# A change to a kernel

A Trainium2 kernel in raw Bass. Each change is traced through the code before it is run; then its result is given, and at the end why.

## The inputs

From the reference program:

~~~python
kernel_name = 'mk_flamingo_gated_d1_seqx_r4_c52ec3'
~~~

The reference program's inputs, by name, type and shape:

~~~text
x: float32 [32, 128, 256]
ctx_1024: float32 [32, 128, 256]
g_xattn: float32 [1]
g_ffn: float32 [1]
L0_xattn_wq_w: float32 [256, 256]
L0_xattn_wq_b: float32 [256]
L0_xattn_wk_w: float32 [256, 256]
L0_xattn_wk_b: float32 [256]
L0_xattn_wv_w: float32 [256, 256]
L0_xattn_wv_b: float32 [256]
L0_xattn_fo_w: float32 [256, 256]
L0_xattn_fo_b: float32 [256]
L0_ffn_weight: float32 [256, 256]
~~~

## The kernel

This version passes the check below. Parts that the changes do not touch are left out, as marked.

~~~python
from contextlib import ExitStack
import concourse.bass as bass
from concourse import mybir
F32 = mybir.dt.float32
F32R = mybir.dt.float32r
ALU = mybir.AluOpType
ACT = mybir.ActivationFunctionType
AX_X = mybir.AxisListType.X
P = 128
HEADS = 16
GROUP = 4
MASKED = -1e30
LN_EPS = 1e-5
TERNARY_EPS = 1e-5
LAG = dict(ln1=0, turn=1, project=5, score=13, value=14, out=20, x1t=21, ffn=21)
CHUNKS = ((0, 1), (2, 3), (4,), (5,))
FIRST = LAG["score"]
AHEAD = 3
C_AHEAD = 2
SLOTS = 26
def gated_block(nc, x, ctx, g_xattn, g_ffn, wq, bq, wk, bk, wv, bv, wo, bo, wf, out, q_dram, k_dram, v_dram,
                attn_dram):
    B, L, D = x.shape
    HD = D // HEADS
    KC = D // P
    NT = B
    NG = NT // GROUP
    N = GROUP * L
    SQ = 4
    R = N // 8
    HV = HD + 1
    assert L == P and D == KC * P and HD == 16 and HEADS == 16 and NT % GROUP == 0 and R == 64
    STEPS = NT + LAG["ffn"]
    OPENED = FIRST - LAG["turn"]
    with ExitStack() as es:
        def sb(name, shape, dt=F32):
            return es.enter_context(nc.sbuf_tensor(name, shape, dt))
        def ps(name):
            return es.enter_context(nc.psum_tensor(name, [P, 512], F32))
        def sem(name):
            return es.enter_context(nc.semaphore(name))
        def sems(name, n):
            return [sem(f"{name}{i}") for i in range(n)]
# ... lines 44 to 46 left out
        xc_t = sb("xc_t", [P, 2, 2, 2 * KC, N], F32R)
# ... lines 48 to 84 left out
        gates_t = sb("gates_t", [P, 2])
        scal = sb("scal", [P, 8])
        p_tr = ps("p_tr")
        p_proj = [ps("p_proj0"), ps("p_proj1")]
        p_score = ps("p_score")
        p_tx = ps("p_tx")
        p_value = ps("p_value")
        p_out = ps("p_out")
        p_ffn = ps("p_ffn")
        p_turn, p_x1t = p_tx[:, 0:256], p_tx[:, 256:512]
        w_loaded = sems("w_loaded", 5)
        bias_loaded = [sem("k_bias_loaded"), sem("v_bias_loaded"), sem("q_bias_loaded")]
        gates_loaded = sem("gates_loaded")
        x_loaded = sems("x_loaded", 8)
        c_loaded = sems("c_loaded", 4)
        y_stored = sems("y_stored", 4)
        nat_written = [sem("k_written"), sem("v_written"), sem("q_written")]
# ... lines 102 to 110 left out
        const_ready = sem("const_ready")
        ones_ready = sem("ones_ready")
        q_bias_scaled = sem("q_bias_scaled")
        is_low_ready = sem("is_low_ready")
# ... lines 115 to 118 left out
        w_hi = sem("w_hi")
        abs_summed = sem("abs_summed")
        abs_total = sem("abs_total")
        setup_chain = sem("setup_chain")
        w_ready = sem("w_ready")
        wf_ready = sem("wf_ready")
# ... lines 125 to 138 left out
        wt_ready = sem("wt_ready")
        wt_meant = sem("wt_meant")
        xn_ready = sem("xn_ready")
        bias_added = sem("bias_added")
        xc_turned = sem("xc_turned")
        xc_hi = sem("xc_hi")
        xc_lo = sem("xc_lo")
        projected = sem("projected")
        nat_ready = sem("nat_ready")
        scored = sem("scored")
        max_done = sem("max_done")
        shift_done = sem("shift_done")
        probs_turned = sem("probs_turned")
# ... lines 152 to 167 left out
        wo_raw = attn_in[:, 0, 1, :].rearrange("p (c d) -> p c d", c=KC)
        w_bank = [p_out, p_ffn, p_value, p_out, p_ffn]
        bo_row = attn
        mean_row = attn_in[:, 1, 0, 0:P]
        ones_f = shifted[:, 0, 0:P]
        q_scale = float(HD) ** -0.5
        KINDS = ((wk_t, 1.0, KC, True), (wv_t, 1.0, KC, False), (wq_t, q_scale, 0, True))
        PAIRS = (("c", 0), ("c", 2), ("x", 0), ("x", 2), ("c", 4), ("c", 6), ("x", 4), ("x", 6))
        def pair_bank(j):
            return p_score if j % 2 else p_tr
        def tr_bank(t):
            return {9: p_tx, 10: p_value}.get(t, p_tr)
        def turns(t):
            return {0: 3, 1: 3, 2: 4, 3: 4, 4: 7, 5: 7, 6: 8, 7: 8}.get(t, t + 1)
        def c_turns(t):
            return {0: 1, 1: 1, 2: 2, 3: 2, 4: 5, 5: 5, 6: 6, 7: 6}.get(t, t + 1)
        def head_minor(w):
            return w.rearrange("p (c i d) -> p c d i", c=KC, i=HEADS)
        def scratch(dram, g):
            if dram is attn_dram:
                return dram[g:g + 1, :, :].rearrange("a p m -> (a p m)")
            n = NT // 2 // NG
            return dram[n * g:n * g + n, :, :, :].rearrange("a m p r -> (a m p r)")
        def chunk_rows(dram, g, c):
            return scratch(dram, g).rearrange("(k c p r) -> c p k r", k=8, c=KC, r=R)[c, :, :, :]
        def class_rows(dram, g, first, n):
            return scratch(dram, g).rearrange("(n f) -> n f", n=P)[first:first + n, :]
        def at(s, stage):
            n = s - LAG[stage]
            return n if 0 <= n < NT else None
        def begun(s, stage):
            return max(0, min(NT, s - LAG[stage] + 1))
        block = es.enter_context(nc.Block())
        @block.sync
        def _(sp):
            def load_x(t):
                if t >= 8:
                    sp.wait_ge(xn_ready, t - 7)
                if t >= SLOTS:
                    sp.wait_ge(y_stored[(t - SLOTS) % 4], 16 * ((t - SLOTS) // 4 + 1))
                sp.dma_start(x_all[:, t % SLOTS, :], x[t, :, :]).then_inc(x_loaded[t % 8], 16)
            def load_c(t):
                if t >= 4:
                    sp.wait_ge(xc_turned, c_turns(t - 4))
                sp.dma_start(c_in[:, t % 4, :], ctx[t, :, :]).then_inc(c_loaded[t % 4], 16)
            def load_weight(i):
                sp.dma_start(w_raw[i], weights[i].rearrange("(c p) d -> p c d", p=P)).then_inc(w_loaded[i], 16)
            def load_bias(i):
                for c in range(KC):
# ... lines 217 to 221 left out
                    sp.dma_start(bias_col[:, KC * i + c:KC * i + c + 1], col,
                                 allow_slow_non_contiguous=True).then_inc(bias_loaded[i], 16)
            def load_gates():
                sp.dma_start(bo_row[:, :], bo.rearrange("(a d) -> a d", a=1).to_broadcast([P, D])
                             ).then_inc(gates_loaded, 16)
                for i, g in enumerate((g_xattn, g_ffn)):
                    sp.dma_start(gates[:, i:i + 1],
                                 g.rearrange("(a d) -> a d", a=1).to_broadcast([P, 1])).then_inc(gates_loaded, 16)
            def read_q(g):
                sp.wait_ge(nat_written[2], 32 * (g + 1))
                if g >= 2:
                    sp.wait_ge(scored, GROUP * (g - 1))
                else:
                    sp.wait_ge(q_zeroed, g + 1)
                for a in range(2):
                    sp.dma_start(q_z[64 * a:64 * a + 64, g % 2, a, :, :].rearrange("p i r -> p (i r)"),
                                 class_rows(q_dram, g, 64 * a, 64)).then_inc(q_stacked[g % 2], 16)
            def read_k(g):
                sp.wait_ge(nat_written[0], 32 * (g + 1))
                if g >= 2:
                    sp.wait_ge(scored, GROUP * (g - 1))
                else:
                    sp.wait_ge(k_zeroed[g], 2)
                for b in range(GROUP):
                    for a in range(2):
                        h = 64 * a + 16 * b
                        sp.dma_start(k_z[h:h + 16, g % 2, b, :, :].rearrange("p i r -> p (i r)"),
                                     class_rows(k_dram, g, h, 16)).then_inc(k_stacked[g % 2], 16)
            def read_v(g):
                sp.wait_ge(nat_written[1], 32 * (g + 1))
                if g >= 2:
                    sp.wait_ge(value_done, GROUP * (g - 1))
                else:
                    sp.wait_ge(v_zeroed[g], 2)
                for b in range(GROUP):
                    sp.dma_start(v_z[32 * b:32 * b + 32, g % 2, b, 0:HD, :].rearrange("p d r -> p (d r)"),
                                 class_rows(v_dram, g, 32 * b, 32)).then_inc(v_stacked[g % 2], 16)
            def write_attn(g):
                sp.wait_ge(attn_turned, GROUP * (g + 1))
                sp.dma_start(attn_dram[g, :, :], attn_t[:, g % 2, :, :].rearrange("p i r -> p (i r)")
                             ).then_inc(attn_written, 16)
# ... lines 263 to 269 left out
            def store(f):
                sp.wait_ge(y_ready, f + 1)
                sp.dma_start(out[f, :, :], x_all[:, f % SLOTS, :]).then_inc(y_stored[f % 4], 16)
            def step(s):
                a = s - LAG["value"]
                if a >= GROUP and a % GROUP == 0 and a // GROUP <= NG:
                    read_attn(a // GROUP - 1)
                if AHEAD <= s + AHEAD < NT:
                    load_x(s + AHEAD)
                if AHEAD <= s + C_AHEAD < NT:
                    load_c(s + C_AHEAD)
                f = at(s - 1, "ffn")
                if f is not None:
                    store(f)
                n = s - LAG["project"]
                if s == FIRST + 2:
                    read_v(1)
                if n >= 2 * GROUP and n % GROUP == 3 and n // GROUP < NG:
                    read_k(n // GROUP)
                if n >= 3 * GROUP and n % GROUP == 0 and n // GROUP <= NG:
                    read_v(n // GROUP - 1)
                    read_q(n // GROUP - 1)
                if 0 <= a < NT and a % GROUP == GROUP - 1:
                    write_attn(a // GROUP)
            load_c(1)
            load_weight(0)
            load_c(3)
            load_x(1)
            load_x(3)
            load_weight(1)
            load_weight(2)
            load_bias(0)
            for t in range(4, 8):
                load_x(t)
            load_c(4)
            load_c(5)
            load_bias(1)
            load_bias(2)
            load_c(6)
            load_c(7)
            load_weight(3)
            load_weight(4)
            load_gates()
            for t in range(8, 12):
                load_x(t)
            read_k(0)
            load_c(8)
            load_c(9)
            load_c(10)
            load_c(11)
            load_x(12)
            read_v(0)
            read_q(0)
            for t in range(13, FIRST + AHEAD):
                load_x(t)
            read_k(1)
            load_c(12)
            load_c(13)
            load_c(14)
            read_q(1)
            for s in range(FIRST, STEPS + 1):
                step(s)
            for i in range(4):
                sp.wait_ge(y_stored[i], 16 * (NT // 4))
        @block.gpsimd
        def _(pool):
# ... lines 336 to 347 left out
            def fill_q(slot):
                pool.memset(q_z[:, slot, :, :, :], 0.0).then_inc(q_zeroed, 1)
            def fill_k(slot, half):
                pool.memset(k_z[:, slot, 2 * half:2 * half + 2, :, :], 0.0).then_inc(k_zeroed[slot], 1)
            def fill_v(slot, half):
                pool.memset(v_z[:, slot, 2 * half:2 * half + 2, :, :], 0.0).then_inc(v_zeroed[slot], 1)
            def order_wo():
                pool.wait_ge(w_loaded[3], 16)
                nc.gpsimd.tensor_copy(wo_raw.rearrange("p c (d i) -> p c d i", i=HEADS),
                                      w_raw[3].rearrange("p c (i d) -> p c d i", i=HEADS)).then_inc(wo_ordered, 1)
            def spreads1(t, n):
                i = t % 8
                pool.wait_ge(mv1_done, t + n)
                nc.gpsimd.tensor_scalar(var1[:, i:i + n], mv1[:, i:i + n, 1], LN_EPS, None, ALU.add
                                        ).then_inc(var1_done, n)
                pool.wait_ge(var1_done, t + n)
                nc.gpsimd.tensor_tensor(rstd1[:, i:i + n], var1[:, i:i + n], neg_half[:, 0:n], ALU.pow
                                        ).then_inc(rstd1_done, n)
                pool.wait_ge(rstd1_done, t + n)
                if n == 1:
                    nc.gpsimd.tensor_scalar(base1[:, i:i + 1], mv1[:, i, 0:1], rstd1[:, i:i + 1], -1.0, ALU.mult,
                                            ALU.mult).then_inc(base1_done, 1)
                else:
                    nc.gpsimd.tensor_tensor(mr1[:, i:i + n], mv1[:, i:i + n, 0], rstd1[:, i:i + n], ALU.mult
                                            ).then_inc(mr1_done, n)
                    pool.wait_ge(mr1_done, t + n)
                    nc.gpsimd.tensor_scalar(base1[:, i:i + n], mr1[:, i:i + n], -1.0, None, ALU.mult
                                            ).then_inc(base1_done, n)
            def normal1(t):
                i = t % 8
                pool.wait_ge(x_loaded[t % 8], 16 * (t // 8 + 1))
                if t >= 4:
                    pool.wait_ge(xc_turned, turns(t - 4))
                pool.wait_ge(base1_done, t + 1)
                nc.gpsimd.tensor_scalar(xn[:, t % 4, :], x_all[:, t % SLOTS, :], rstd1[:, i:i + 1], base1[:, i:i + 1],
                                        ALU.mult, ALU.add).then_inc(xn_ready, 1)
            def gains2(o):
                i = o % 2
# ... lines 386 to 390 left out
                if o == 0:
                    pool.wait_ge(setup_chain, 4)
                if o >= 2:
                    pool.wait_ge(y_ready, o - 1)
# ... lines 395 to 397 left out
            def add_bias(o):
                if o == 0:
                    pool.wait_ge(bo_ready, 1)
                pool.wait_ge(xn_ready, o + 1)
                nc.gpsimd.tensor_tensor(x_all[:, o % SLOTS, :], x_all[:, o % SLOTS, :], bo_gated[:, :], ALU.add
                                        ).then_inc(bias_added, 1)
            def step(s):
                t = at(s, "ln1")
                if t is not None:
                    spreads1(t, 1)
                    normal1(t)
                o = at(s, "out")
                if o is not None:
                    gains2(o)
                o = s + 5 - LAG["out"]
                if 0 <= o < NT:
                    add_bias(o)
                if FIRST <= s < FIRST + 2:
                    fill_v(1, s - FIRST)
            fill_k(0, 0)
            fill_k(0, 1)
            fill_q(0)
            fill_q(1)
            spreads1(0, 4)
            for t in range(4):
                normal1(t)
            fill_k(1, 0)
            order_wo()
            spreads1(4, 4)
            for t in range(4, 8):
                normal1(t)
            fill_k(1, 1)
            spreads1(8, 4)
            for t in range(8, 12):
                normal1(t)
            spreads1(12, 1)
            normal1(12)
            for s in range(FIRST, STEPS):
                step(s)
        @block.scalar
        def _(act):
            def load_c(t):
                act.dma_start(c_in[:, t, :], ctx[t, :, :]).then_inc(c_loaded[t], 16)
            def load_x(t):
                act.dma_start(x_all[:, t, :], x[t, :, :]).then_inc(x_loaded[t], 16)
            def weight_hi(i):
                w, scale, _, minor = KINDS[i]
                act.wait_ge(w_transposed, i + 1)
                src = w_bank[i][:, :]
                to = w[:, 0, :, :].rearrange("p c d -> p (c d)")
                if minor:
                    src = head_minor(src)
                    to = to.rearrange("p (c d i) -> p c d i", c=KC, i=HEADS)
                act.activation(to, src, ACT.Copy, scale=scale).then_inc(w_hi, 1)
            def weights_of():
                act.wait_ge(w_transposed, 4)
                act.activation(wo_t[:, :], w_bank[3][:, :], ACT.Copy).then_inc(w_hi, 1)
                act.wait_ge(w_loaded[4], 16)
                act.activation(wt[:, :],
                               w_raw[4].rearrange("p c d -> p (c d)"), ACT.Abs,
                               accum_out=scal[:, 0:1]).then_inc(abs_summed, 1)
            def gates_of():
                act.wait_ge(gates_loaded, 48)
                act.activation(gates_t[:, :], gates[:, :], ACT.Tanh).then_inc(gates_tanh, 1)
                act.wait_ge(gates_tanh, 1)
                act.activation(bo_gated[:, :], bo_row[:, :], ACT.Copy, scale=gates_t[:, 0:1]).then_inc(bo_ready, 1)
            def write_chunk(g, c):
                act.wait_ge(nat_ready, 6 * g + c + 1)
                act.dma_start(chunk_rows((k_dram, v_dram, q_dram)[c // KC], g, c % KC),
                              nat[:, c, :].rearrange("p (k r) -> p k r", r=R)).then_inc(nat_written[c // KC], 16)
            def keep_chunk(g, c):
                i = 6 * g + c
                act.wait_ge(projected, i + 1)
                if g == 0:
                    if c // KC < 2:
                        act.wait_ge(bias_loaded[c // KC], 16 * KC)
                    else:
                        act.wait_ge(q_bias_scaled, 1)
                if g > 0:
                    act.wait_ge(nat_written[c // KC], 32 * g)
                src, to = p_proj[i % 2][:, :], nat[:, c, :]
                if KINDS[c // KC][3]:
                    src = src.rearrange("p (q h y) -> p h q y", q=SQ, h=8)
                    to = to.rearrange("p (h q y) -> p h q y", q=SQ, h=8)
                else:
                    src = src.rearrange("p (w h y) -> p h w y", w=8, h=8)
                    to = to.rearrange("p (h w y) -> p h w y", w=8, h=8)
                act.activation(to, src, ACT.Identity, bias=bias_col[:, c:c + 1]).then_inc(nat_ready, 1)
                write_chunk(g, c)
            def pair_hi(j):
                what, t = PAIRS[j]
                b = 0 if what == "x" else KC
                act.wait_ge(xc_turned, j + 1)
                to = xc_t[:, t // GROUP, 0, b:b + KC, t % GROUP * L:t % GROUP * L + 2 * L]
                act.activation(to.rearrange("p k (t l) -> p k t l", t=2),
                               pair_bank(j)[:, :].rearrange("p (t k l) -> p k t l", t=2, k=KC), ACT.Copy
                               ).then_inc(xc_hi, 1)
            def tile_hi(t):
                g, o = t // GROUP, t % GROUP * L
                act.wait_ge(xc_turned, t + 1)
                if g >= 2:
                    act.wait_ge(projected, 6 * (g - 1))
                act.activation(xc_t[:, g % 2, 0, :, o:o + L], tr_bank(t)[:, :].rearrange("p (b l) -> p b l", b=2 * KC),
                               ACT.Copy).then_inc(xc_hi, 1)
            def step(s):
                o = at(s, "x1t")
                if o is not None:
                    act.wait_ge(x1_turned, o + 1)
                    if o >= 2:
                        act.wait_ge(ffn_done, o - 1)
                    act.activation(x1_t[:, o % 2, 0, :], p_x1t, ACT.Copy).then_inc(x1_hi, 1)
                t = at(s, "turn")
                if t is not None:
                    tile_hi(t)
                n = at(s, "project")
                chunks = () if n is None else CHUNKS[n % GROUP]
                e = at(s, "score")
                if e is not None:
                    act.wait_ge(probs_turned, e + 1)
                    if e == 0:
                        act.wait_ge(masks_ready, 2)
                    if e >= 2:
                        act.wait_ge(value_done, e - 1)
                    for half in range(2):
                        act.activation(probs_t[:, e % 2, :, half, :],
                                       p_turn.rearrange("p (k i) -> p k i", i=HEADS), ACT.Exp,
                                       bias=half_bias[:, half:half + 1]).then_inc(exp_done, 1)
                for c in chunks:
                    keep_chunk(n // GROUP, c)
            for t in (0, 2):
                load_c(t)
            for t in (0, 2):
                load_x(t)
            act.wait_ge(ones_ready, 1)
            act.activation(scal[:, 7:8], ones_f[:, 0:1], ACT.Copy).then_inc(warmed, 1)
            pair_hi(0)
            weight_hi(0)
            pair_hi(1)
            weight_hi(1)
            keep_chunk(0, 0)
            keep_chunk(0, 1)
            weight_hi(2)
            pair_hi(2)
            pair_hi(3)
            keep_chunk(0, 2)
            keep_chunk(0, 3)
            pair_hi(4)
            keep_chunk(0, 4)
            pair_hi(5)
            keep_chunk(0, 5)
            keep_chunk(1, 0)
            pair_hi(6)
            keep_chunk(1, 1)
            pair_hi(7)
            keep_chunk(1, 2)
            weights_of()
            keep_chunk(1, 3)
            tile_hi(8)
            keep_chunk(1, 4)
            tile_hi(9)
            keep_chunk(1, 5)
            tile_hi(10)
            tile_hi(11)
            gates_of()
            for s in range(FIRST, STEPS):
                step(s)
        @block.vector
        def _(dve):
            def fill_v(slot, half):
                dve.memset(v_z[:, slot, 2 * half:2 * half + 2, :, :], 0.0).then_inc(v_zeroed[slot], 1)
            def ones_v(slot):
                dve.wait_ge(v_zeroed[slot], 2)
                for b in range(GROUP):
                    dve.memset(v_z[32 * b:32 * b + 32, slot, b, HD, :], 1.0).then_inc(v_ones[slot], 1)
            def weight_lo(i):
                w, scale, _, minor = KINDS[i]
                dve.wait_ge(w_hi, i + 1)
                for kc in range(KC):
                    src = w_bank[i][:, kc * D:kc * D + D]
                    hi, lo = w[:, 0, kc, :], w[:, 1, kc, :]
                    if minor:
                        src = src.rearrange("p (i d) -> p d i", i=HEADS)
                        hi, lo = (v.rearrange("p (d i) -> p d i", i=HEADS) for v in (hi, lo))
                    dve.scalar_tensor_tensor(out=lo, in0=src, scalar=scale, in1=hi.bitcast(F32),
                                             op0=ALU.mult, op1=ALU.subtract).then_inc(w_ready, 1)
            def scale_q_bias():
                dve.wait_ge(bias_loaded[2], 16 * KC)
                dve.tensor_scalar(bias_col[:, 2 * KC:3 * KC], bias_col[:, 2 * KC:3 * KC], q_scale, None, ALU.mult
                                  ).then_inc(q_bias_scaled, 1)
            def masks():
                dve.wait_ge(const_ready, 6)
                dve.tensor_reduce(is_low[:, :], in_class[:, :].rearrange("p (b s) -> p s b", s=2)[:, 1:2, :], AX_X,
                                  ALU.add).then_inc(is_low_ready, 1)
                dve.wait_ge(is_low_ready, 1)
                dve.tensor_scalar(half_bias[:, 0:1], is_low[:, :], MASKED, None, ALU.mult).then_inc(masks_ready, 1)
                dve.tensor_scalar(half_bias[:, 1:2], is_low[:, :], -1.0, -MASKED, ALU.add, ALU.mult
                                  ).then_inc(masks_ready, 1)
            def ternary(part):
                above, below = x1_t[:, 0, :, :], x1_t[:, 1, :, :]
                above, below = (v.rearrange("p x d -> p (x d)") for v in (above, below))
                if part == 0:
                    dve.wait_ge(gates_tanh, 1)
                    dve.wait_ge(abs_total, 1)
                    dve.tensor_scalar(scal[:, 1:2], p_out[:, 0:1], 1.0 / (D * D), TERNARY_EPS, ALU.mult, ALU.max
                                      ).then_inc(setup_chain, 1)
                    dve.wait_ge(setup_chain, 1)
                    dve.tensor_scalar(scal[:, 2:3], scal[:, 1:2], 0.5, None, ALU.mult).then_inc(setup_chain, 1)
                    dve.tensor_scalar(scal[:, 3:4], scal[:, 1:2], -0.5, None, ALU.mult).then_inc(setup_chain, 1)
                    dve.tensor_tensor(scal[:, 4:5], scal[:, 1:2], gates_t[:, 1:2], ALU.mult).then_inc(setup_chain, 1)
                elif part == 1:
                    dve.wait_ge(setup_chain, 4)
                    dve.wait_ge(w_transposed, 5)
                    dve.tensor_scalar(above, w_bank[4][:, :], scal[:, 2:3], None, ALU.is_gt).then_inc(setup_chain, 1)
                elif part == 2:
                    dve.tensor_scalar(below, w_bank[4][:, :], scal[:, 3:4], None, ALU.is_lt).then_inc(setup_chain, 1)
                elif part == 3:
                    dve.wait_ge(setup_chain, 6)
                    dve.tensor_tensor(wt[:, :], above.bitcast(F32), below.bitcast(F32), ALU.subtract).then_inc(wt_ready, 1)
                else:
                    dve.wait_ge(wt_meant, 1)
                    dve.tensor_tensor(wf_t[:, :].rearrange("p (c d) -> p c d", c=KC),
                                      wt[:, :].rearrange("p (c d) -> p c d", c=KC),
                                      p_ffn[:, 0:D].rearrange("p (a d) -> p a d", a=1).to_broadcast([P, KC, D]),
                                      ALU.subtract).then_inc(wf_ready, 1)
            def statistics1(t, n):
                for u in range(t, t + n):
                    dve.wait_ge(x_loaded[u % 8], 16 * (u // 8 + 1))
                    if u >= 8:
                        dve.wait_ge(mv1_done, u - 7)
                    dve.bn_stats(stats1[:, u % 8, :], x_all[:, u % SLOTS, :]).then_inc(stats1_done, 1)
                dve.wait_ge(stats1_done, t + n)
                for u in range(t, t + n):
                    if u >= 8:
                        dve.wait_ge(xn_ready, u - 7)
                    dve.bn_aggr(mv1[:, u % 8, :], stats1[:, u % 8, :]).then_inc(mv1_done, 1)
            def pair_lo(j):
                what, t = PAIRS[j]
                b = 0 if what == "x" else KC
                dve.wait_ge(xc_hi, j + 1)
                part = [xc_t[:, t // GROUP, i, b:b + KC, t % GROUP * L:t % GROUP * L + 2 * L].rearrange(
                    "p k (t l) -> p k t l", t=2) for i in range(2)]
                dve.tensor_tensor(part[1], pair_bank(j)[:, :].rearrange("p (t k l) -> p k t l", t=2, k=KC),
                                  part[0].bitcast(F32), ALU.subtract).then_inc(xc_lo, 1)
            def tile_lo(t):
                g, o = t // GROUP, t % GROUP * L
                dve.wait_ge(xc_hi, t + 1)
                dve.tensor_tensor(xc_t[:, g % 2, 1, :, o:o + L], tr_bank(t)[:, :].rearrange("p (b l) -> p b l", b=2 * KC),
                                  xc_t[:, g % 2, 0, :, o:o + L].bitcast(F32), ALU.subtract).then_inc(xc_lo, 1)
            def step(s):
                f = at(s - 1, "ffn")
                if f is not None:
                    dve.wait_ge(ffn_done, f + 1)
                    dve.wait_ge(gain2_done, f + 1)
                    dve.scalar_tensor_tensor(out=x_all[:, f % SLOTS, :], in0=p_ffn[:, 0:D],
                                             scalar=gain2[:, f % 2:f % 2 + 1],
                                             in1=x_all[:, f % SLOTS, :], op0=ALU.mult, op1=ALU.add).then_inc(y_ready, 1)
                t = at(s, "ln1")
                if t is not None:
                    statistics1(t, 1)
                e = at(s, "score")
                if e is not None:
                    scores = p_score[:, 0:256].rearrange("p (k j) -> p k j", j=HEADS)
                    dve.wait_ge(scored, e + 1)
                    dve.tensor_reduce(row_max[:, :], scores, AX_X, ALU.max).then_inc(max_done, 1)
                    dve.wait_ge(max_done, e + 1)
                    if e >= 2:
# ... lines 664 to 668 left out
                if v is not None:
# ... lines 670 to 674 left out
                    dve.tensor_tensor(attn[:, :].rearrange("p (k d) -> p k d", d=HD), out3[:, :, 0:HD],
                                      recip[:, :].rearrange("p (k a) -> p k a", a=1).to_broadcast([P, 16, HD]),
                                      ALU.mult).then_inc(attn_kept, 1)
                o = at(s, "x1t")
                if o is not None:
# ... lines 680 to 692 left out
                if t is not None:
                    tile_lo(t)
                o = at(s, "out")
                if o is not None:
                    dve.wait_ge(out_done, o + 1)
                    dve.wait_ge(bias_added, o + 1)
                    dve.scalar_tensor_tensor(out=x_all[:, o % SLOTS, :], in0=p_out[:, 0:D], scalar=gates_t[:, 0:1],
                                             in1=x_all[:, o % SLOTS, :], op0=ALU.mult, op1=ALU.add).then_inc(x1_ready, 1)
                    dve.wait_ge(x1_ready, o + 1)
                    if o >= 2:
# ... lines 703 to 705 left out
                    dve.bn_aggr(mv2[:, o % 2, :], stats2[:, o % 2, :]).then_inc(mv2_done, 1)
                if s == FIRST + 2:
                    ones_v(1)
                if FIRST < s <= FIRST + 5:
                    ternary(s - FIRST - 1)
            dve.memset(ones_f[:, :], 1.0).then_inc(ones_ready, 1)
            fill_v(0, 0)
            fill_v(0, 1)
            pair_lo(0)
            weight_lo(0)
            pair_lo(1)
            statistics1(0, 4)
            weight_lo(1)
            statistics1(4, 4)
            weight_lo(2)
            scale_q_bias()
            pair_lo(2)
            pair_lo(3)
            masks()
            ones_v(0)
            pair_lo(4)
            pair_lo(5)
            statistics1(8, 4)
            pair_lo(6)
            pair_lo(7)
            statistics1(OPENED, 1)
            for t in range(8, OPENED):
                tile_lo(t)
            for s in range(FIRST, STEPS + 1):
                step(s)
        @block.tensor
        def _(pe):
            def turn_weight(i):
                pe.wait_ge(w_loaded[i], 16)
                if i == 3:
                    pe.wait_ge(wo_ordered, 1)
                w = wo_raw if i == 3 else w_raw[i]
                for kc in range(KC):
                    for oc in range(KC):
                        o = kc * D + oc * P
                        last = pe.transpose(w_bank[i][:, o:o + P], w[:, oc, kc * P:kc * P + P], ident[:, :])
                last.then_inc(w_transposed, 1)
            def scores(e):
                g, u = e // GROUP, e % GROUP
                if u == 0:
                    pe.wait_ge(q_stacked[g % 2], 16 * 2 * (g // 2 + 1))
                    pe.wait_ge(k_stacked[g % 2], 16 * 8 * (g // 2 + 1))
                if e == 0:
                    pe.wait_ge(xc_lo, len(PAIRS))
                else:
                    pe.wait_ge(shift_done, e)
                cols = p_score[:, 0:256].rearrange("p (z b s j) -> p z s b j", z=2, b=GROUP, s=2)
                for s2 in range(2):
                    for sl in range(2):
                        for sq in range(SQ):
                            r = 16 * sq + 8 * sl + 4 * s2 + u
                            last = pe.matmul(cols[32 * sq:32 * sq + 32, s2, sl, :, :],
                                             q_z[:, g % 2, :, :, :].rearrange("p a i r -> p (a i) r")[:, :, r],
                                             k_z[:, g % 2, :, :, :].rearrange("p b i r -> p (b i) r")[:, :, r],
                                             start=True, stop=True)
                last.then_inc(scored, 1)
            def turn_probs(s, e):
                pe.wait_ge(shift_done, e + 1)
                if e >= 1:
                    pe.wait_ge(exp_done, 2 * e)
                else:
                    pe.wait_ge(xc_lo, 10)
                if begun(s, "x1t") > 0:
                    pe.wait_ge(x1_lo, begun(s, "x1t"))
                for s2 in range(2):
                    last = pe.transpose(p_turn[:, P * s2:P * s2 + P], shifted[:, e % 2, P * s2:P * s2 + P], ident[:, :])
                last.then_inc(probs_turned, 1)
            def values(v):
# ... lines 779 to 784 left out
                if v >= 1:
                    pe.wait_ge(attn_kept, v)
                else:
                    pe.wait_ge(xc_lo, 11)
                cells = p_value[:, 0:16 * HV].rearrange("p (z b a d) -> p z a b d", z=2, b=GROUP, a=2)
                for s2 in range(2):
                    for a in range(2):
                        for sq in range(SQ):
                            r = 16 * sq + 8 * a + 4 * s2 + u
                            last = pe.matmul(cells[32 * sq:32 * sq + 32, s2, a, :, :],
                                             probs_t[:, v % 2, 8 * s2 + 2 * sq + a, :, :].rearrange("p x i -> p (x i)"),
                                             v_z[:, g % 2, :, :, :].rearrange("p b d r -> p (b d) r")[:, :, r],
                                             start=True, stop=True)
                last.then_inc(value_done, 1)
            PARTS = ((0, 0), (0, 1), (1, 0))
            def project(g, c):
                i = 6 * g + c
                if g == 0 and c % KC == 0:
                    pe.wait_ge(w_ready, c + KC)
                if g >= 2:
                    if c == 0:
                        pe.wait_ge(xc_lo, GROUP * (g + 1))
                elif c % KC == 0:
                    pe.wait_ge(xc_lo, (c_turns if c < 2 * KC else turns)(GROUP * g + 3))
                if i >= 2:
                    pe.wait_ge(nat_ready, i - 1)
                w, _, src, _ = KINDS[c // KC]
                o = c % KC * P
                for kc in range(KC):
                    for ws, ms in PARTS:
                        last = pe.matmul(p_proj[i % 2][:, :], w[:, ws, kc, o:o + P], xc_t[:, g % 2, ms, src + kc, :],
                                         start=(kc == 0 and (ws, ms) == PARTS[0]),
                                         stop=(kc == KC - 1 and (ws, ms) == PARTS[-1]))
                last.then_inc(projected, 1)
            def turn_pair(j):
                what, t = PAIRS[j]
                if j == 0:
                    pe.wait_ge(const_ready, 4)
                if j >= 2:
                    pe.wait_ge(xc_lo, j - 1)
                for u in range(t, t + 2):
                    if what == "x":
                        pe.wait_ge(xn_ready, u + 1)
                        src = xn[:, u % 4, :]
                    else:
                        pe.wait_ge(c_loaded[u % 4], 16 * (u // 4 + 1))
                        src = c_in[:, u % 4, :]
                    for kc in range(KC):
                        o = (u - t) * KC * L + kc * L
                        last = pe.transpose(pair_bank(j)[:, o:o + L], src[:, kc * P:kc * P + P], ident[:, :])
                last.then_inc(xc_turned, 1)
            def turn_tile(t):
                pe.wait_ge(xn_ready, t + 1)
                pe.wait_ge(c_loaded[t % 4], 16 * (t // 4 + 1))
                if t == 10:
                    pe.wait_ge(w_ready, 3 * KC)
                elif t != 9:
                    pe.wait_ge(xc_lo, {8: 7, 11: 9}.get(t, t))
                for i in range(2 * KC):
                    src = xn[:, t % 4, i * P:i * P + P] if i < KC else c_in[:, t % 4, (i - KC) * P:(i - KC) * P + P]
                    last = pe.transpose(tr_bank(t)[:, i * L:(i + 1) * L], src, ident[:, :])
                last.then_inc(xc_turned, 1)
            def mean_weights():
                pe.wait_ge(mean_ready, 1)
                pe.wait_ge(wt_ready, 1)
                for kc in range(KC):
                    last = pe.matmul(p_ffn[:, 0:D], mean_row[:, :], wt[:, kc * D:(kc + 1) * D], start=(kc == 0),
                                     stop=(kc == KC - 1))
                last.then_inc(wt_meant, 1)
            def sum_abs():
                pe.wait_ge(abs_summed, 1)
                pe.wait_ge(ones_ready, 1)
                pe.wait_ge(w_hi, 4)
                pe.matmul(p_out[:, 0:1], ones_f[:, :], scal[:, 0:1], start=True, stop=True).then_inc(abs_total, 1)
            def step(s):
                e = at(s, "score")
                if e is not None:
                    scores(e)
                v = at(s, "value")
                if v is not None:
                    values(v)
                o = at(s, "x1t")
                if o is not None:
                    pe.wait_ge(x1_ready, o + 1)
                    if o >= 1:
                        pe.wait_ge(x1_lo, o)
                    if begun(s - 1, "score") > 0:
                        pe.wait_ge(exp_done, 2 * begun(s - 1, "score"))
                    for kc in range(KC):
                        last = pe.transpose(p_x1t[:, kc * L:(kc + 1) * L], x_all[:, o % SLOTS, kc * P:kc * P + P], ident[:, :])
                    last.then_inc(x1_turned, 1)
                t = at(s, "turn")
                if t is not None:
                    turn_tile(t)
                o = at(s, "out")
                if o is not None:
                    g, q = o // GROUP, o % GROUP
                    if q == 0:
                        pe.wait_ge(attn_loaded[g % 2], 16 * KC * (g // 2 + 1))
                    if o >= 1:
                        pe.wait_ge(x1_ready, o)
                    else:
                        pe.wait_ge(wf_ready, 1)
                    for kc in range(KC):
                        last = pe.matmul(p_out[:, 0:D], attn_in[:, g % 2, kc, q * P:q * P + P],
                                         wo_t[:, kc * D:(kc + 1) * D], start=(kc == 0), stop=(kc == KC - 1))
                    last.then_inc(out_done, 1)
                n = at(s, "project")
                chunks = () if n is None else CHUNKS[n % GROUP]
                for c in chunks[:1]:
                    project(n // GROUP, c)
                if e is not None:
                    turn_probs(s, e)
                for c in chunks[1:]:
                    project(n // GROUP, c)
                f = at(s, "ffn")
                if f is not None:
                    pe.wait_ge(x1_lo, f + 1)
                    if f >= 1:
                        pe.wait_ge(y_ready, f)
                    for kc in range(KC):
                        for part in range(2):
                            last = pe.matmul(p_ffn[:, 0:D], x1_t[:, f % 2, part, kc * L:(kc + 1) * L],
                                             wf_t[:, kc * D:(kc + 1) * D], start=(kc + part == 0),
                                             stop=(kc == KC - 1 and part == 1))
                    last.then_inc(ffn_done, 1)
                if s == FIRST + 4:
                    mean_weights()
            turn_pair(0)
            turn_weight(0)
            turn_pair(1)
            project(0, 0)
            turn_weight(1)
            project(0, 1)
            turn_weight(2)
            project(0, 2)
            turn_pair(2)
            turn_pair(3)
            project(0, 3)
            turn_pair(4)
            project(0, 4)
            turn_pair(5)
            project(0, 5)
            project(1, 0)
            turn_pair(6)
            project(1, 1)
            turn_pair(7)
            project(1, 2)
            pe.wait_ge(w_ready, KC)
            turn_weight(3)
            pe.wait_ge(w_ready, 2 * KC)
            turn_weight(4)
            project(1, 3)
            turn_tile(8)
            project(1, 4)
            turn_tile(9)
            project(1, 5)
            turn_tile(10)
            sum_abs()
            turn_tile(11)
            for s in range(FIRST, STEPS):
                step(s)
_INS = ["x", "ctx_1024", "g_xattn", "g_ffn", "L0_xattn_wq_w", "L0_xattn_wq_b", "L0_xattn_wk_w", "L0_xattn_wk_b",
        "L0_xattn_wv_w", "L0_xattn_wv_b", "L0_xattn_fo_w", "L0_xattn_fo_b", "L0_ffn_weight"]
def kernel(**inputs):
    import concourse.bacc as _bacc
# ... lines 951 to 954 left out
    for name in _INS:
        a = _np.ascontiguousarray(inputs[name])
        arrays[f"in_{name}"] = a
        args.append(nc.dram_tensor(f"in_{name}", a.shape, mybir.dt.from_np(a.dtype), kind="ExternalInput").ap())
    args.append(nc.dram_tensor("out_x", inputs["x"].shape, F32, kind="ExternalOutput").ap())
    batches, tokens, dim = inputs["x"].shape
    for name, shape in (("q", (batches // 2, 4 * dim // P, P, tokens // 2)),
# ... lines 962 to 964 left out
        args.append(nc.dram_tensor(f"scratch_{name}", shape, F32, kind="Internal").ap())
# ... lines 966 to 969 left out
~~~

## The check

Each version is built for the chip and then run in the instruction-level simulator with its race detector on. The run must end, and the outputs must be finite and agree with the reference within bounds. A version can fail by a data race, a semaphore race, a deadlock, NaN or inf, wrong values, a read of memory that it has not written, or a refusal by the build. The simulator fills memory that was never written with NaN and refuses most reads of bytes that still belong to an earlier tile.

## Change 1, to the kernel above

~~~diff
--- before.py
+++ after.py
@@ -92,6 +92,7 @@
         p_out = ps("p_out")
         p_ffn = ps("p_ffn")
         p_turn, p_x1t = p_tx[:, 0:256], p_tx[:, 256:512]
+        p_abs = p_score[:, 256:257]
         w_loaded = sems("w_loaded", 5)
         bias_loaded = [sem("k_bias_loaded"), sem("v_bias_loaded"), sem("q_bias_loaded")]
         gates_loaded = sem("gates_loaded")
@@ -142,6 +143,7 @@
         bias_added = sem("bias_added")
         xc_turned = sem("xc_turned")
         xc_hi = sem("xc_hi")
+        opened_hi = sem("opened_hi")
         xc_lo = sem("xc_lo")
         projected = sem("projected")
         nat_ready = sem("nat_ready")
@@ -172,15 +174,18 @@
         ones_f = shifted[:, 0, 0:P]
         q_scale = float(HD) ** -0.5
         KINDS = ((wk_t, 1.0, KC, True), (wv_t, 1.0, KC, False), (wq_t, q_scale, 0, True))
-        PAIRS = (("c", 0), ("c", 2), ("x", 0), ("x", 2), ("c", 4), ("c", 6), ("x", 4), ("x", 6))
+        PAIRS = (("c", 0), ("c", 2), ("c", 4), ("c", 6), ("x", 0), ("x", 2), ("x", 4), ("x", 6))
+        PLACES = ((0, 0), (0, 1), (0, 2), (0, 3), (1, 0), (1, 1), (0, 4), (0, 5), (1, 2), (1, 3), (1, 4), (1, 5))
+        def place(g, c):
+            return PLACES.index((g, c)) if g < 2 else 6 * g + c
         def pair_bank(j):
-            return p_score if j % 2 else p_tr
+            return (p_tr, p_score, p_tx)[j % 3]
         def tr_bank(t):
-            return {9: p_tx, 10: p_value}.get(t, p_tr)
+            return {8: p_tx, 10: p_value, 11: p_out}.get(t, p_tr)
         def turns(t):
-            return {0: 3, 1: 3, 2: 4, 3: 4, 4: 7, 5: 7, 6: 8, 7: 8}.get(t, t + 1)
+            return 5 + t // 2 if t < 8 else t + 1
         def c_turns(t):
-            return {0: 1, 1: 1, 2: 2, 3: 2, 4: 5, 5: 5, 6: 6, 7: 6}.get(t, t + 1)
+            return 1 + t // 2 if t < 8 else t + 1
         def head_minor(w):
             return w.rearrange("p (c i d) -> p c d i", c=KC, i=HEADS)
         def scratch(dram, g):
@@ -312,19 +317,18 @@
             load_gates()
             for t in range(8, 12):
                 load_x(t)
+            for t in range(8, 12):
+                load_c(t)
             read_k(0)
-            load_c(8)
-            load_c(9)
-            load_c(10)
-            load_c(11)
             load_x(12)
             read_v(0)
+            load_x(13)
+            load_x(14)
             read_q(0)
-            for t in range(13, FIRST + AHEAD):
-                load_x(t)
+            load_c(12)
+            load_x(15)
+            load_c(13)
             read_k(1)
-            load_c(12)
-            load_c(13)
             load_c(14)
             read_q(1)
             for s in range(FIRST, STEPS + 1):
@@ -421,15 +425,15 @@
             spreads1(0, 4)
             for t in range(4):
                 normal1(t)
-            fill_k(1, 0)
-            order_wo()
             spreads1(4, 4)
             for t in range(4, 8):
                 normal1(t)
-            fill_k(1, 1)
+            order_wo()
             spreads1(8, 4)
             for t in range(8, 12):
                 normal1(t)
+            fill_k(1, 0)
+            fill_k(1, 1)
             spreads1(12, 1)
             normal1(12)
             for s in range(FIRST, STEPS):
@@ -462,11 +466,11 @@
                 act.wait_ge(gates_tanh, 1)
                 act.activation(bo_gated[:, :], bo_row[:, :], ACT.Copy, scale=gates_t[:, 0:1]).then_inc(bo_ready, 1)
             def write_chunk(g, c):
-                act.wait_ge(nat_ready, 6 * g + c + 1)
+                act.wait_ge(nat_ready, place(g, c) + 1)
                 act.dma_start(chunk_rows((k_dram, v_dram, q_dram)[c // KC], g, c % KC),
                               nat[:, c, :].rearrange("p (k r) -> p k r", r=R)).then_inc(nat_written[c // KC], 16)
             def keep_chunk(g, c):
-                i = 6 * g + c
+                i = place(g, c)
                 act.wait_ge(projected, i + 1)
                 if g == 0:
                     if c // KC < 2:
@@ -537,28 +541,24 @@
             keep_chunk(0, 0)
             keep_chunk(0, 1)
             weight_hi(2)
+            keep_chunk(0, 2)
             pair_hi(2)
+            keep_chunk(0, 3)
             pair_hi(3)
-            keep_chunk(0, 2)
-            keep_chunk(0, 3)
             pair_hi(4)
+            pair_hi(5)
+            keep_chunk(1, 0)
+            keep_chunk(1, 1)
             keep_chunk(0, 4)
-            pair_hi(5)
             keep_chunk(0, 5)
-            keep_chunk(1, 0)
             pair_hi(6)
-            keep_chunk(1, 1)
             pair_hi(7)
             keep_chunk(1, 2)
             weights_of()
             keep_chunk(1, 3)
-            tile_hi(8)
+            gates_of()
             keep_chunk(1, 4)
-            tile_hi(9)
             keep_chunk(1, 5)
-            tile_hi(10)
-            tile_hi(11)
-            gates_of()
             for s in range(FIRST, STEPS):
                 step(s)
         @block.vector
@@ -592,14 +592,15 @@
                 dve.tensor_scalar(half_bias[:, 0:1], is_low[:, :], MASKED, None, ALU.mult).then_inc(masks_ready, 1)
                 dve.tensor_scalar(half_bias[:, 1:2], is_low[:, :], -1.0, -MASKED, ALU.add, ALU.mult
                                   ).then_inc(masks_ready, 1)
+            def mean_abs():
+                dve.wait_ge(abs_total, 1)
+                dve.tensor_scalar(scal[:, 1:2], p_abs, 1.0 / (D * D), TERNARY_EPS, ALU.mult, ALU.max
+                                  ).then_inc(setup_chain, 1)
             def ternary(part):
                 above, below = x1_t[:, 0, :, :], x1_t[:, 1, :, :]
                 above, below = (v.rearrange("p x d -> p (x d)") for v in (above, below))
                 if part == 0:
                     dve.wait_ge(gates_tanh, 1)
-                    dve.wait_ge(abs_total, 1)
-                    dve.tensor_scalar(scal[:, 1:2], p_out[:, 0:1], 1.0 / (D * D), TERNARY_EPS, ALU.mult, ALU.max
-                                      ).then_inc(setup_chain, 1)
                     dve.wait_ge(setup_chain, 1)
                     dve.tensor_scalar(scal[:, 2:3], scal[:, 1:2], 0.5, None, ALU.mult).then_inc(setup_chain, 1)
                     dve.tensor_scalar(scal[:, 3:4], scal[:, 1:2], -0.5, None, ALU.mult).then_inc(setup_chain, 1)
@@ -638,9 +639,19 @@
                     "p k (t l) -> p k t l", t=2) for i in range(2)]
                 dve.tensor_tensor(part[1], pair_bank(j)[:, :].rearrange("p (t k l) -> p k t l", t=2, k=KC),
                                   part[0].bitcast(F32), ALU.subtract).then_inc(xc_lo, 1)
+            def tile_parts(t):
+                g, o = t // GROUP, t % GROUP * L
+                dve.wait_ge(xc_turned, t + 1)
+                dve.wait_ge(projected, place(0, 5) + 1)
+                dve.tensor_copy(xc_t[:, g % 2, 0, :, o:o + L], tr_bank(t)[:, :].rearrange("p (b l) -> p b l", b=2 * KC)
+                                ).then_inc(opened_hi, 1)
+                dve.wait_ge(opened_hi, t - 7)
+                low_part(t)
             def tile_lo(t):
+                dve.wait_ge(xc_hi, len(PAIRS) + t - OPENED + 1)
+                low_part(t)
+            def low_part(t):
                 g, o = t // GROUP, t % GROUP * L
-                dve.wait_ge(xc_hi, t + 1)
                 dve.tensor_tensor(xc_t[:, g % 2, 1, :, o:o + L], tr_bank(t)[:, :].rearrange("p (b l) -> p b l", b=2 * KC),
                                   xc_t[:, g % 2, 0, :, o:o + L].bitcast(F32), ALU.subtract).then_inc(xc_lo, 1)
             def step(s):
@@ -710,7 +721,6 @@
                     ternary(s - FIRST - 1)
             dve.memset(ones_f[:, :], 1.0).then_inc(ones_ready, 1)
             fill_v(0, 0)
-            fill_v(0, 1)
             pair_lo(0)
             weight_lo(0)
             pair_lo(1)
@@ -720,17 +730,21 @@
             weight_lo(2)
             scale_q_bias()
             pair_lo(2)
+            masks()
             pair_lo(3)
-            masks()
-            ones_v(0)
             pair_lo(4)
             pair_lo(5)
+            fill_v(0, 1)
+            ones_v(0)
             statistics1(8, 4)
             pair_lo(6)
             pair_lo(7)
             statistics1(OPENED, 1)
-            for t in range(8, OPENED):
-                tile_lo(t)
+            tile_parts(8)
+            tile_parts(9)
+            mean_abs()
+            tile_parts(10)
+            tile_parts(11)
             for s in range(FIRST, STEPS + 1):
                 step(s)
         @block.tensor
@@ -751,7 +765,7 @@
                     pe.wait_ge(q_stacked[g % 2], 16 * 2 * (g // 2 + 1))
                     pe.wait_ge(k_stacked[g % 2], 16 * 8 * (g // 2 + 1))
                 if e == 0:
-                    pe.wait_ge(xc_lo, len(PAIRS))
+                    pe.wait_ge(setup_chain, 1)
                 else:
                     pe.wait_ge(shift_done, e)
                 cols = p_score[:, 0:256].rearrange("p (z b s j) -> p z s b j", z=2, b=GROUP, s=2)
@@ -769,7 +783,7 @@
                 if e >= 1:
                     pe.wait_ge(exp_done, 2 * e)
                 else:
-                    pe.wait_ge(xc_lo, 10)
+                    pe.wait_ge(xc_lo, 9)
                 if begun(s, "x1t") > 0:
                     pe.wait_ge(x1_lo, begun(s, "x1t"))
                 for s2 in range(2):
@@ -797,8 +811,12 @@
                                              start=True, stop=True)
                 last.then_inc(value_done, 1)
             PARTS = ((0, 0), (0, 1), (1, 0))
+            def warm(n):
+                pe.wait_ge(ones_ready, 1)
+                for _ in range(n):
+                    pe.matmul(p_proj[1][:, 0:P], ones_f[:, :], ones_f[:, :], start=True, stop=True)
             def project(g, c):
-                i = 6 * g + c
+                i = place(g, c)
                 if g == 0 and c % KC == 0:
                     pe.wait_ge(w_ready, c + KC)
                 if g >= 2:
@@ -820,8 +838,8 @@
                 what, t = PAIRS[j]
                 if j == 0:
                     pe.wait_ge(const_ready, 4)
-                if j >= 2:
-                    pe.wait_ge(xc_lo, j - 1)
+                if j >= 3:
+                    pe.wait_ge(xc_lo, j - 2)
                 for u in range(t, t + 2):
                     if what == "x":
                         pe.wait_ge(xn_ready, u + 1)
@@ -838,8 +856,10 @@
                 pe.wait_ge(c_loaded[t % 4], 16 * (t // 4 + 1))
                 if t == 10:
                     pe.wait_ge(w_ready, 3 * KC)
-                elif t != 9:
-                    pe.wait_ge(xc_lo, {8: 7, 11: 9}.get(t, t))
+                elif t == 11:
+                    pe.wait_ge(w_hi, 4)
+                else:
+                    pe.wait_ge(xc_lo, {8: 6, 9: 7, OPENED: 10}.get(t, t))
                 for i in range(2 * KC):
                     src = xn[:, t % 4, i * P:i * P + P] if i < KC else c_in[:, t % 4, (i - KC) * P:(i - KC) * P + P]
                     last = pe.transpose(tr_bank(t)[:, i * L:(i + 1) * L], src, ident[:, :])
@@ -854,8 +874,8 @@
             def sum_abs():
                 pe.wait_ge(abs_summed, 1)
                 pe.wait_ge(ones_ready, 1)
-                pe.wait_ge(w_hi, 4)
-                pe.matmul(p_out[:, 0:1], ones_f[:, :], scal[:, 0:1], start=True, stop=True).then_inc(abs_total, 1)
+                pe.wait_ge(xc_lo, len(PAIRS))
+                pe.matmul(p_abs, ones_f[:, :], scal[:, 0:1], start=True, stop=True).then_inc(abs_total, 1)
             def step(s):
                 e = at(s, "score")
                 if e is not None:
@@ -910,24 +930,27 @@
                     last.then_inc(ffn_done, 1)
                 if s == FIRST + 4:
                     mean_weights()
+            warm(6)
             turn_pair(0)
+            warm(1)
             turn_weight(0)
             turn_pair(1)
+            warm(4)
             project(0, 0)
             turn_weight(1)
             project(0, 1)
             turn_weight(2)
             project(0, 2)
             turn_pair(2)
+            project(0, 3)
             turn_pair(3)
-            project(0, 3)
             turn_pair(4)
+            turn_pair(5)
+            project(1, 0)
+            project(1, 1)
             project(0, 4)
-            turn_pair(5)
             project(0, 5)
-            project(1, 0)
             turn_pair(6)
-            project(1, 1)
             turn_pair(7)
             project(1, 2)
             pe.wait_ge(w_ready, KC)
@@ -936,11 +959,11 @@
             turn_weight(4)
             project(1, 3)
             turn_tile(8)
+            turn_tile(9)
             project(1, 4)
-            turn_tile(9)
-            project(1, 5)
             turn_tile(10)
             sum_abs()
+            project(1, 5)
             turn_tile(11)
             for s in range(FIRST, STEPS):
                 step(s)
~~~

### Trace

1. Diff by hunk.
 - `p_abs` is column 256 of `p_score`; new semaphore `opened_hi`.
 - `PAIRS` reordered; `PLACES`/`place` added; `pair_bank` rotates over p_tr, p_score, p_tx; `tr_bank`, `turns`, `c_turns` change.
 - SP: load order for x and c tiles 8 to 15.
 - Pool: `fill_k(1,*)` and `order_wo` move later.
 - ACT: `place` in write/keep; new order; tile_hi(8..11) dropped; gates_of earlier.
 - DVE: `mean_abs`, `tile_parts`, `low_part`; new `tile_lo` wait; `fill_v(0,1)` and `masks` moved.
 - PE: new waits in scores, turn_probs, turn_pair, turn_tile, sum_abs; `warm`; new order.

2. Constants: P=128, KC=2, D=256, FIRST=13, OPENED=12. At s=13 the turn stage takes tile 12. Pairs count 8, tiles 8 to 11 bring `xc_turned` and `xc_lo` to 12.

3. Do `turns` and `c_turns` match the new pairs? Pair 0..3 are c0, c2, c4, c6; pair 4..7 are x0, x2, x4, x6. c_turns(0)=1, (3)=2, (4)=3, (7)=4; turns(0)=5, (3)=6, (4)=7, (7)=8. Each is the count that follows the pair holding that tile. For t=8 both give 9, the first tile turn. The WAR guards on `c_in` and `xn` therefore name the correct transposes.

4. PSUM rotation. Pair j reuses the bank of j-3 and waits `xc_lo >= j-2`, which pair_lo(j-3) supplies; pair_hi preceded it through `xc_hi`. Last users: p_tx pair 5, p_tr pair 6, p_score pair 7. Tile 8 (p_tx) waits 6; tile 9 (p_tr) waits 7; both close. Tile 10 (p_value, w_bank[2]) waits `w_ready` 6, the last weight_lo(2). Tile 11 (p_out, w_bank[3]) waits `w_hi` 4, ACT's only reader; w_bank[0] was closed by `pe.wait_ge(w_ready, KC)` before turn_weight(3). Tile 12 (p_tr) waits 10, which is tile 9's low part. Tile 13 waits 13, tile 12's low part.

5. Next occupants. turn_probs(0) on p_tx waits `xc_lo` 9, tile 8 finished. values(0) on p_value waits 11, tile 10 finished. The first `out` at s=20 waits `wf_ready`, which ternary part 4 raises after tile_parts(11) on DVE; its predecessor on that queue, `wt_meant`, arrives through later work, and PE's project(2,0) has already waited `xc_lo` 12. p_out is covered.

6. Is `p_abs` safe beside scores? sum_abs waits `xc_lo` 8, so pair 7 has left p_score. The matmul has start=True and N=1. DVE reads it in mean_abs after `abs_total`, and that read raises `setup_chain` to 1. scores(0) waits `setup_chain` 1 before writing the bank. No ACT access to p_score remains after pair_hi(7). The bank collision warned of in the Trainium skill's PSUM page cannot occur. Only DVE increments the semaphore, to 1 here and to 4 in ternary(0), so `>=1` has one meaning.

7. Projection numbering. PE order: (0,0),(0,1),(0,2),(0,3),(1,0),(1,1),(0,4),(0,5),(1,2),(1,3),(1,4),(1,5). That is PLACES exactly, and ACT's keep order is the same. Bank i%2 with `nat_ready >= i-1` frees the bank of place i-2. From g=2, 6*g+c continues at 12. A first trip, i=2: nat_ready 1; a middle, (0,4), i=6: nat_ready 5, kept by (1,0); the last, i=11: nat_ready 10, kept by (1,3).

8. Data for projections. (0,0) waits xc_lo 2; (1,0) waits c_turns(7)=4; (0,4) waits turns(3)=6, x0..x3 present; (1,4) waits 8. Weight waits 2, 4, 6 stay on group 0 and each kind's group 0 goes before group 1. (1,0) is kept after `nat_written[0]` 32, both group-0 K writes, whose issue precedes it on ACT.

9. tile_parts writes xc_t slot 0 (g=2). Are readers done? `projected >= place(0,5)+1 = 8` covers every group-0 chunk, since (0,5) is place 7. Previous ACT writes there were seen by pair_lo through xc_hi. `opened_hi` reaches 1..4 and is waited as t-7 = 1..4, so the high part has landed before low_part reads it. The copy takes one PSUM input and writes SBUF F32R, a tile type that weight_lo and pair_lo feed from DVE too; legal by engine access.

10. xc_hi now skips four tiles. tile_hi(12) makes it 9; tile_lo(12) waits 8+12-12+1 = 9. tile_lo(13) waits 10. tile_hi(12) writes slot 1 after projected 12, all of group 1. project(2,0) waits xc_lo 12, exactly 8+4.

11. `warm`: six fp32 matmuls into p_proj[1] after ones_ready 1, DVE's first instruction. Nobody reads p_proj[1] before project(0,1), whose first matmul has start=True and clears the bits of the bank. The Trainium skill's TensorE page has matmuls complete in program order, so the write order holds. ones_f is `shifted[:,0]`, which is rewritten only after scored 1, behind sum_abs on PE.

12. Deadlock walk. Pair 4 needs xn_ready 2: Pool makes tiles 0..3 with no turn wait. Pair 6 needs xn_ready 6: normal1(4,5) need xc_turned 5, normal1(6,7) need 6, both already passed. order_wo follows normal1(7), and turn_weight(3) comes behind pair 7, so nothing circles. Tile 8 needs xn_ready 9: stats 8..11 wait x_loaded 32 and xn_ready 4, and DVE reaches them after pair_lo(5). Load_c(8..11) need xc_turned 3 and 4.

13. DVE then blocks in statistics1(12) on load_x(12), behind read_k(0), which needs nat_written[0] 32 and k_zeroed[0]; both early. tile_parts(9), then mean_abs waits abs_total: PE needs tile 10 (xn_ready 11, w_ready 6), project(1,4) (nat_ready 9) and abs_summed from weights_of after keep(1,2); none needs DVE beyond pair_lo(7). SP: read_v(0) needs v_zeroed[0] 2, placed before stats 8; load_c(12) needs xc_turned 9; load_c(13) 10; read_k(1) needs fill_k(1,*), which Pool runs after normal1(11), needing xc_turned 8. load_x(15) needs xn_ready 8. All run down.

14. gates_of earlier: it waits gates_loaded 48, issued by SP before load_x(8). It reads `attn` as bo_row; DVE overwrites attn only after value_done, behind exp_done, which follows on ACT. ternary(0) still waits gates_tanh and setup_chain 1, then brings the count to 4 as gains2 and part 1 expect.

15. Lines 48 to 84 (buffers), parts of step, values, gains2, read_attn, load_bias and kernel are left out; possible aliases there, which the moved fills might meet, are not guessed at.

16. Forecast: every changed count agrees with its producer. The riskiest access is `p_abs` inside the score bank, closed by `pe.wait_ge(setup_chain, 1)`; next is the early overwrite of xc_t, closed by `projected` 8. A pass is expected.

Verdict before the run: it passes the check (chance of passing: 88 in 100).

### Result

The version passed the check. It also gave the right result on a Trainium2 chip.

## Why change 1 passed

A near version failed with a data race:

~~~text
PsumBankConflict: PSUM bank conflict (core 0): DVE READ(p_score) and the earlier PE WRITE(p_score) both use PSUM bank 3, partitions 0-31, and nothing orders them: the earlier instruction is PE instruction #237 and engine DVE is only synchronized with PE instructions through #222.
Prior Instruction I-3003 :  PE Matmult wait:S[shift_done]>=2 out=[dt.float32@p_score_set:[[512, 32], [32, 4], [1, 16]]] in=[dt.float32@k_z_set+2:[[8192, 128], [64, 64]], dt.float32@q_z_set+2:[[4096, 128], [64, 32]]] start_tensor_calc=True stop_tensor_calc=True tile_size=(128, 32) tile_position=(0, 0) 
[cut]
~~~

From that version to this one:

~~~diff
--- before.py
+++ after.py
@@ -593,4 +593,8 @@
                 dve.tensor_scalar(half_bias[:, 1:2], is_low[:, :], -1.0, -MASKED, ALU.add, ALU.mult
                                   ).then_inc(masks_ready, 1)
+            def mean_abs():
+                dve.wait_ge(abs_total, 1)
+                dve.tensor_scalar(scal[:, 1:2], p_abs, 1.0 / (D * D), TERNARY_EPS, ALU.mult, ALU.max
+                                  ).then_inc(setup_chain, 1)
             def ternary(part):
                 above, below = x1_t[:, 0, :, :], x1_t[:, 1, :, :]
@@ -598,7 +602,4 @@
                 if part == 0:
                     dve.wait_ge(gates_tanh, 1)
-                    dve.wait_ge(abs_total, 1)
-                    dve.tensor_scalar(scal[:, 1:2], p_abs, 1.0 / (D * D), TERNARY_EPS, ALU.mult, ALU.max
-                                      ).then_inc(setup_chain, 1)
                     dve.wait_ge(setup_chain, 1)
                     dve.tensor_scalar(scal[:, 2:3], scal[:, 1:2], 0.5, None, ALU.mult).then_inc(setup_chain, 1)
@@ -740,6 +741,9 @@
             pair_lo(7)
             statistics1(OPENED, 1)
-            for t in range(8, OPENED):
-                tile_parts(t)
+            tile_parts(8)
+            tile_parts(9)
+            mean_abs()
+            tile_parts(10)
+            tile_parts(11)
             for s in range(FIRST, STEPS + 1):
                 step(s)
@@ -762,5 +766,5 @@
                     pe.wait_ge(k_stacked[g % 2], 16 * 8 * (g // 2 + 1))
                 if e == 0:
-                    pe.wait_ge(xc_lo, len(PAIRS))
+                    pe.wait_ge(setup_chain, 1)
                 else:
                     pe.wait_ge(shift_done, e)
~~~

The easiest place to break is `p_abs = p_score[:, 256:257]`: the sum of absolute weights sits in the bank that every `scores(e)` writes.

Here `mean_abs()` runs between `tile_parts(9)` and `tile_parts(10)`. Its read of `p_abs` raises `setup_chain` to 1, and `scores(0)` holds at `pe.wait_ge(setup_chain, 1)`. All later score matmuls follow on PE. In the other direction, `sum_abs` waits `xc_lo` 8, when `pair_lo(7)` has finished with the bank.

The near version read `p_abs` inside `ternary(0)`, at the end of DVE's step FIRST + 1, and let `scores(0)` go on `xc_lo` 8. By then DVE's shift for e = 1 could have brought `shift_done` to 2, which is all that `scores(2)` waits for. The message names that write, I-3003 with `wait:S[shift_done]>=2`, against a DVE READ of `p_score` in bank 3. The reader's id is cut; it is likely the `scal[:, 1:2]` instruction, since the reduction for e = 2 waits `scored` 3.

The columns are disjoint (0 to 255 against 256). The rule, from the message and the Trainium skill's PSUM page, is that two engines must be ordered per bank and 32-partition quadrant, not per address.

The trace in hindsight. The forecast was right. Step 6 decided it: it found the shared bank and both orderings, through `xc_lo` 8 and `setup_chain` 1. One count is false. Step 11 says "six fp32 matmuls into p_proj[1]"; `warm(6)`, `warm(1)` and `warm(4)` give eleven. All eleven precede `project(0,1)`, so its conclusion stands. Steps 11 and 14 rest partly on left-out lines of DVE's `step`: the write of `shifted`, and the waits before `attn` is rewritten. The pass settles for the simulator the doubt of step 15 about aliases met by the moved fills, and the deadlock walks of steps 12 and 13; the chip run gave the right result.

To carry over. When a small PSUM result is parked in spare columns of a bank that another engine's work reuses, check that its last read is ordered before the next occupant's first write. Disjoint columns do not help, and a later step's write can overtake a read placed late in the queue.
